# A change to a kernel

A Trainium2 kernel in raw Bass. Each change is traced through the code before it is run; then its result is given, and at the end why.

## The inputs

From the reference program:

~~~python
kernel_name = 'mk_hybrid_d2_jaxref_r8_174a96'
~~~

The reference program's inputs, by name, type and shape:

~~~text
L0_attn_a_x: float32 [2, 1024, 128]
L0_attn_a_Wq: float32 [1024, 128]
L0_attn_a_Wk: float32 [256, 128]
L0_attn_a_Wv: float32 [256, 128]
L0_attn_a_Wo: float32 [128, 1024]
L0_attn_a_qA: float32 [8, 128]
L0_attn_a_qB: float32 [1024, 8]
L0_attn_a_kA: float32 [8, 128]
L0_attn_a_kB: float32 [256, 8]
L0_attn_a_vA: float32 [8, 128]
L0_attn_a_vB: float32 [256, 8]
L0_attn_a_oA: float32 [8, 1024]
L0_attn_a_oB: float32 [128, 8]
L0_attn_b_Wq: float32 [128, 128]
L0_attn_b_bq: float32 [128]
L0_attn_b_Wk: float32 [128, 128]
L0_attn_b_bk: float32 [128]
L0_attn_b_Wv: float32 [128, 128]
L0_attn_b_bv: float32 [128]
L0_attn_b_Wo: float32 [128, 128]
L0_attn_b_bo: float32 [128]
L0_ffn_gate_query: float32 [16, 128]
L0_ffn_log_temp: float32 []
L0_ffn_w1: float32 [16, 128, 512]
L0_ffn_b1: float32 [16, 512]
L0_ffn_w2: float32 [16, 512, 128]
L0_ffn_b2: float32 [16, 128]
L1_attn_a_Wq: float32 [128, 128]
L1_attn_a_Wk: float32 [128, 128]
L1_attn_a_Wv: float32 [128, 128]
L1_attn_a_Wo: float32 [128, 128]
L1_attn_b_time_decay: float32 [128]
L1_attn_b_time_first: float32 [128]
L1_attn_b_time_mix_k: float32 [1, 1, 128]
L1_attn_b_time_mix_v: float32 [1, 1, 128]
L1_attn_b_time_mix_r: float32 [1, 1, 128]
L1_attn_b_W_key: float32 [128, 128]
L1_attn_b_W_value: float32 [128, 128]
L1_attn_b_W_receptance: float32 [128, 128]
L1_attn_b_W_output: float32 [128, 128]
L1_ffn_ln1_w: float32 [128]
L1_ffn_c_attn_w: float32 [128, 384]
L1_ffn_c_proj_w: float32 [128, 128]
L1_ffn_ln2_w: float32 [128]
L1_ffn_router_w: float32 [128, 8]
L1_ffn_w1: float32 [128, 2048]
L1_ffn_w2: float32 [2048, 128]
~~~

## The kernel

This version passes the check below. Parts that the changes do not touch are left out, as marked.

~~~python
from contextlib import ExitStack, contextmanager
import concourse.bass as bass
from concourse import mybir
import numpy as np
F32 = mybir.dt.float32
U32 = mybir.dt.uint32
BF16 = mybir.dt.bfloat16
F32R = mybir.dt.float32r
ALU = mybir.AluOpType
ACT = mybir.ActivationFunctionType
AX = mybir.AxisListType.X
P = 128
B, T = 2, 1024
NT = T // P
TT = B * NT
N = B * T
HALF = 512
MASKED = -1.0e30
NQ, NKV, HD, RANK = 16, 4, 64, 8
REP = NQ // NKV
# ... lines 21 to 43 left out
    S.nc.multi_engine_barrier(list(S.nc.engines), sems_to_clear=range(min(nums), max(nums) + 1))
# ... lines 45 to 63 left out
def layer_norm(S, src, wcol=None):
# ... lines 65 to 102 left out
def products(S, units):
    on_dve = [u.add_scale is not None or u.row_bias is not None or (n % 2 == 0 and u.func is None) for n, u in enumerate(units)]
    before = [sum(on_dve[:n + 1]) for n in range(len(units))]
    def used(u):
        return max(sl.stop for sl, _ in u.chains)
    with phase(S, 3) as (block, (bank_ready, dve_read, act_read)):
# ... lines 109 to 121 left out
        def _(dve):
            for n, u in enumerate(units):
# ... lines 124 to 126 left out
                bank = S.PS[0:u.rows, n % 4, 0:used(u)]
                if u.add_scale is not None:
                    dve.scalar_tensor_tensor(u.dst, bank, u.add_scale, u.dst, ALU.mult, ALU.add).then_inc(dve_read, 1)
                elif u.row_bias is not None:
                    dve.tensor_tensor(u.dst.rearrange("p (t c) -> p t c", c=P), bank.rearrange("p (t c) -> p t c", c=P),
                                      u.row_bias.unsqueeze(1).to_broadcast([P, HALF // P, P]), ALU.add).then_inc(dve_read, 1)
                elif u.scale is not None:
                    dve.tensor_scalar(u.dst, bank, u.scale, None, ALU.mult).then_inc(dve_read, 1)
                elif u.bias is not None:
                    dve.tensor_scalar(u.dst, bank, u.bias, None, ALU.add).then_inc(dve_read, 1)
                else:
                    dve.tensor_copy(u.dst, bank).then_inc(dve_read, 1)
        @block.scalar
        def _(act):
            for n, u in enumerate(units):
# ... lines 142 to 144 left out
                bank = S.PS[0:u.rows, n % 4, 0:used(u)]
                act.activation(u.dst, bank, u.func or (ACT.Identity if u.bias is not None else ACT.Copy),
                               bias=u.bias if u.bias is not None else 0.0,
                               scale=u.scale if u.scale is not None else 1.0).then_inc(act_read, 1)
def channel_units(S, w, dst, src=None, bias=None, func=None, scale=None):
# ... lines 150 to 152 left out
def token_units(S, w, dst, src=None, add_scale=None, bias=None):
    src = S.XTf if src is None else src
    units = []
# ... lines 156 to 167 left out
PBUFS, LAG = 4, 2
def row_jobs(nk):
    if nk(NT - 1) == 1:
        return [("window", (i,), side) for side in range(2) for i in range(4)], []
# ... lines 172 to 174 left out
def side_jobs(ng, nu, nk, use_max, lead):
    steps = [[] for _ in range(ng * nu + LAG + 5)]
# ... lines 177 to 179 left out
    if use_max:
        first, second = row_jobs(nk)
        for g in range(ng):
            jobs = [("rows", g, job) for job in first + second]
            whole = ("turn", g, (0, 1))
            if g >= lead:
                s0 = 1 + (g - lead) * nu
                late = 3 if g == lead and second else 0
                spread(jobs, s0 + late, max(1, nu - 2 - late))
                steps[s0 + max(1, nu - 3)].append(whole)
# ... lines 190 to 195 left out
    units = units_of(nk)
    for g in range(ng):
        for side in range(2):
            steps[1 + g * nu + last_unit(units, side) + LAG + 1].append(("divide", g, side))
# ... lines 200 to 202 left out
def four_heads(S, Q, K, V, AO, nk, tri, use_max, SLOTS):
    units, PS, nu, ng = units_of(nk), S.PS, len(units_of(nk)), B * NH // 4
    lead = 0 if not use_max else 2 if nu < 4 else 1
    steps = side_jobs(ng, nu, nk, use_max, lead)
# ... lines 207 to 211 left out
    pairs, ring = (2, (4, 5, 6)) if use_max else (3, (6,))
    rows_of_stack = 75 if use_max else 72
    keys = P * nk(NT - 1)
    n_load = 4 if keys == T else 6
    total = ng * nu
    second_batch = {(0, 1, 2)[i] if nu < 4 else (1, 4, 7)[i]: i for i in range(3)}
    chunks = [(split_b(x)[:, b, :], dst, b) for b in range(B) for x, dst in ((Q, S.q_parts), (K, S.k_parts))]
    def masked_units(U):
        return sum(meets(units[V % nu]) for V in range(U + 1))
    def meets(unit):
        side, kt, _ = unit
        return tri == "window" or 4 * side <= kt < 4 * side + 4
    def c_landed(e):
        return 64 * sum(f[1] % SLOTS == e[1] % SLOTS for f in turns[:turn_at[e] + 1])
    with phase(S, 27) as (block, sems):
        (cols_ready, exp_done, masked, pv_done, evicted, job_ready, job_read, split_done, c_split, c_copied,
         summed, part_done, rest_dve, rest_pool, zeroed, v_ready, ones_set) = sems[:17]
        stored, loaded, c_loaded = sems[17:19], sems[19:23], sems[23:27]
        def spare(e, w):
            return PS[:, ring[number[e] % len(ring)], 0:w]
        def c_psum(e):
            return spare(e, 64)[0:48 * len(e[2]), :].bitcast(BF16)
        def slot(g, i):
            return 4 * (g % SLOTS) + i
        @block.sync
        def _(sp):
            def load_group(g):
                b, h0 = divmod(4 * g, NH)
                if g >= SLOTS:
                    sp.wait_ge(cols_ready, 2 * nu * (g - SLOTS + 1))
                sp.wait_ge(stored[b], 16 * 6)
                at = slice(slot(g, 0), slot(g, 0) + 4)
                if keys == T:
                    sp.dma_start(S.Kst[0:72, at, :],
                                 S.k_parts[b, :, :, h0:h0 + 4, :].rearrange("j d h t -> (j d) h t").unsqueeze(0).to_broadcast([3, 24, 4, T])).then_inc(loaded[g % SLOTS], 16)
                else:
                    for copy in range(3):
                        sp.dma_start(S.Kst[24 * copy:24 * (copy + 1), at, :],
                                     S.k_parts[b, :, :, h0:h0 + 4, 0:keys].rearrange("j d h t -> (j d) h t")).then_inc(loaded[g % SLOTS], 16)
                for part in range(3):
                    sp.dma_start(S.Qst[24 * part:24 * (part + 1), at, :],
                                 S.q_parts[b, part, :, h0:h0 + 4, :].unsqueeze(0).to_broadcast([3, HD8, 4, T])).then_inc(loaded[g % SLOTS], 16)
            def load_c(e):
                k, g, sides = turn_at[e], e[1], e[2]
                w = 12 * len(sides)
                sp.wait_ge(c_copied, k + 1)
                for i in range(4):
                    sp.dma_start(S.Qst[72:75, slot(g, i), HALF * sides[0]:HALF * (sides[-1] + 1)],
                                 S.ct[w * i:w * (i + 1), k % 2, :]).then_inc(c_loaded[g % SLOTS], 16)
            if use_max:
                for row in range(72, 75):
                    sp.dma_start(S.Kst[row:row + 1, :, :], S.ones_b[0:4 * SLOTS * keys // P, :]).then_inc(ones_set, 16)
            def store_batch(b):
                for i in range(3):
                    for n in (2 * b, 2 * b + 1):
                        sp.wait_ge(part_done, 2 * i + n % 2 + 6 * b + 1)
                        sp.dma_start(chunks[n][1][b, i].rearrange("d h t -> h d t"), S.parts[:, n % 2, i, :]).then_inc(stored[b], 16)
            store_batch(0)
            for g in range(SLOTS):
                load_group(g)
            for e in turns:
                if e[1] < lead:
                    load_c(e)
            store_batch(1)
            for g in range(ng):
                for e in turns:
                    if e[1] == g + lead and g + lead >= lead:
                        load_c(e)
                if g + SLOTS < ng:
                    load_group(g + SLOTS)
        @block.tensor
        def _(pe):
            def cols(U, i):
                (g, u), n = divmod(U, nu), (4 * U + i) // 2
                side, kt, c0 = units[u]
                if i == 0 and u == 0:
                    pe.wait_ge(loaded[g % SLOTS], 16 * n_load * (g // SLOTS + 1))
                if i == 0 and use_max and kt == 0:
                    pe.wait_ge(c_loaded[g % SLOTS], c_landed(next(e for e in turns if e[1] == g and side in e[2])))
                    if U == 0:
                        pe.wait_ge(ones_set, 48)
                if i % 2 == 0 and n >= pairs:
                    pe.wait_ge(exp_done, n - pairs + 1)
                bank = 2 * (n % pairs) + i % 2
                m = pe.matmul(PS[:, bank, c0:HALF], S.Kst[0:rows_of_stack, slot(g, i), kt * P:(kt + 1) * P],
                              S.Qst[0:rows_of_stack, slot(g, i), side * HALF + c0:(side + 1) * HALF], start=True,
                              stop=not (use_max and meets(units[u])), skip_group_check=True)
                if use_max and meets(units[u]):
                    c1 = HALF if tri == "window" else c0 + P
                    m = pe.matmul(PS[:, bank, c0:c1], S.ident_b[:], S.tri_k[:, 0:c1 - c0], start=False,
                                  stop=True, skip_group_check=True)
                if i % 2:
                    m.then_inc(cols_ready, 1)
            def values(U):
                g, u = divmod(U, nu)
                side, kt, c0 = units[u]
                b, h0 = divmod(4 * g, NH)
                pe.wait_ge(exp_done, 2 * (U + 1))
                if u == 0 and h0 == 0:
                    pe.wait_ge(v_ready, b + 1)
                if not use_max and meets(units[u]):
                    pe.wait_ge(masked, masked_units(U))
                if kt == 0 and U:
                    pe.wait_ge(evicted, 2 * g + side)
                for i in range(4):
                    m = pe.matmul(PS[32 * i:32 * (i + 1), 7, c0:HALF], S.Vx[:, NT * b + kt, h0 + i, :],
                                  S.Pt[:, U % PBUFS, i, c0:HALF], start=kt == 0, stop=u == last_unit(units, side),
                                  skip_group_check=True)
                m.then_inc(pv_done, 1)
            def scores(e):
                _, g, (kind, heads, j) = e
                if number[e] == 0 or order[number[e] - 1][:2] != ("rows", g):
                    pe.wait_ge(loaded[g % SLOTS], 16 * n_load * (g // SLOTS + 1))
                bank = spare(e, HALF)
                def piece(i, jq, at, k0, k1, first):
                    return pe.matmul(bank[:, at:at + k1 - k0], S.Qst[0:72, slot(g, i), jq * P:(jq + 1) * P],
                                     S.Kst[0:72, slot(g, i), k0:k1], start=first, stop=False, skip_group_check=True)
                def hide(out):
                    return pe.matmul(out, S.ident_b[:], S.tri_q[:].unsqueeze(1).to_broadcast([P, out.shape[1], P]), start=False,
                                     stop=True, skip_group_check=True)
                i = heads[0]
                if kind == "full":
                    m = piece(i, j, 0, 0, HALF, True)
                    if j == 3:
                        m = hide(bank[:, 3 * P:].unsqueeze(1))
                elif kind == "tail":
                    piece(i, j, 0, HALF, T, True)
                    m = hide(bank[:, 3 * P:].unsqueeze(1))
                elif kind == "three":
                    k0 = (j - 2) * P
                    piece(i, j, 0, k0, k0 + 3 * P, True)
                    m = hide(bank[:, 2 * P:3 * P].unsqueeze(1))
                elif kind == "pairs":
                    piece(i, 1, 0, 0, 2 * P, True)
                    piece(i, 5, 2 * P, HALF, HALF + 2 * P, False)
                    m = hide(bank.rearrange("p (n c) -> p n c", n=2)[:, :, P:])
                elif kind == "quads":
                    for n, i in enumerate(heads):
                        piece(i, 0, 2 * P * n, 0, P, n == 0)
                        piece(i, 4, 2 * P * n + P, HALF, HALF + P, False)
                    m = hide(bank.rearrange("p (n c) -> p n c", n=4))
                else:
                    for n in range(4):
                        piece(i, 4 * j + n, P * n, 0, P, n == 0)
                    m = hide(bank.rearrange("p (n c) -> p n c", n=4))
                return m
            def side_job(e):
                n = number[e]
                if n >= len(ring):
                    pe.wait_ge(job_read, n - len(ring) + 1)
                if e[0] == "rows":
                    m = scores(e)
                elif e[0] == "turn":
                    pe.wait_ge(c_split, turn_at[e] + 1)
                    m = pe.transpose(c_psum(e), S.cs[:, turn_at[e] % 2, 0:48 * len(e[2])], S.ident_b[:])
                else:
                    out = 2 * e[1] + e[2]
                    pe.wait_ge(evicted, out + 1)
                    for t in range(4):
                        m = pe.transpose(spare(e, HALF)[:, t * P:(t + 1) * P], S.Oc[:, out % 2, t * P:(t + 1) * P], S.ident[:])
                m.then_inc(job_ready, 1)
            for s, events in enumerate(steps):
                U = s - 1
                mid = sum(e[0] == "rows" for e in events) // 2 if U >= 0 else 0
                if 0 <= U < total:
                    cols(U, 0)
                    cols(U, 1)
                for e in events[:mid]:
                    side_job(e)
                if 0 <= U - LAG < total:
                    values(U - LAG)
                if 0 <= U < total:
                    cols(U, 2)
                    cols(U, 3)
                for e in events[mid:]:
                    side_job(e)
        def evict(eng, V):
            (g, u), side = divmod(V, nu), units[V % nu][0]
            if u == last_unit(units, side):
                out = 2 * g + side
                eng.wait_ge(pv_done, V + 1)
                if out >= 2:
                    eng.wait_ge(job_read, number["divide", (out - 2) // 2, out % 2] + 1)
                if use_max:
                    eng.activation(S.Oc[:, out % 2, :], PS[:, 7, :], ACT.Copy).then_inc(evicted, 1)
                else:
                    eng.tensor_copy(S.Oc[:, out % 2, :], PS[:, 7, :]).then_inc(evicted, 1)
        @block.scalar
        def _(act):
            def parts(b, i):
                for n in (2 * b, 2 * b + 1):
                    if i:
                        if b == 0:
                            act.wait_ge(rest_dve, 2 * (i - 1) + n % 2 + 1)
                        else:
                            act.wait_ge(rest_pool, 2 * (i - 1) + n % 2 + 1)
                    elif b:
                        act.wait_ge(stored[0], 16 * 6)
                    act.activation(S.parts[:, n % 2, i, :], chunks[n][0], ACT.Copy).then_inc(part_done, 1)
            for i in range(3):
                parts(0, i)
            for s in range(1, total + LAG + 2):
                U = s - 1
                if U in second_batch:
                    parts(1, second_batch[U])
                for half in range(2):
                    if U < total:
                        side, kt, c0 = units[U % nu]
                        if U >= PBUFS and half == 0:
                            act.wait_ge(pv_done, U - PBUFS + 1)
                        n = 2 * U + half
                        act.wait_ge(cols_ready, n + 1)
                        bank = 2 * (n % pairs)
                        act.activation(S.Pt[:, U % PBUFS, 2 * half:2 * half + 2, c0:HALF], PS[:, bank:bank + 2, c0:HALF], ACT.Exp).then_inc(exp_done, 1)
                    if use_max and half == 0 and 0 <= U - LAG < total:
                        evict(act, U - LAG)
        @block.gpsimd
        def _(pool):
            pool.memset(S.Vx[:], 0.0).then_inc(zeroed, 1)
            pool.wait_ge(zeroed, 1)
            pool.memset(S.Vx[:, :, :, HD8:HD8 + 1], 1.0)
            for b in range(B):
                pool.tensor_copy(S.Vx[:, NT * b:NT * (b + 1), :, 0:HD8], V[:, b].rearrange("p t (h e) -> p t h e", e=HD8)).then_inc(v_ready, 1)
            for U in range(total):
                if U in second_batch:
                    i = second_batch[U]
                    for n in (2, 3):
                        pool.wait_ge(part_done, 6 + 2 * i + n % 2 + 1)
                        if i < 2:
                            x = chunks[n][0]
                            pool.tensor_tensor(x, x, S.parts[:, n % 2, i, :], ALU.subtract).then_inc(rest_pool, 1)
                side, kt, c0 = units[U % nu]
                if not use_max and meets(units[U % nu]):
                    pool.wait_ge(exp_done, 2 * (U + 1))
                    block_of = S.Pt[:, U % PBUFS, :, c0:c0 + P]
                    pool.affine_select(block_of, block_of, pattern=[[0, 4], [1, P]], compare_op=ALU.is_ge, fill=0.0, base=0,
                                       channel_multiplier=-1).then_inc(masked, 1)
        @block.vector
        def _(dve):
            own = Chain(dve, split_done)
            for i in range(2):
                for n in range(2):
                    dve.wait_ge(part_done, 2 * i + n + 1)
                    x = chunks[n][0]
                    dve.tensor_tensor(x, x, S.parts[:, n, i, :], ALU.subtract).then_inc(rest_dve, 1)
            def split_shift(e):
                k, g, sides = turn_at[e], e[1], e[2]
                dve.wait_ge(job_read, last_rows[e] + 1)
                if 1 in sides and nk(NT - 1) > 1:
                    later = S.nmax[:, g % 2, :, 4:8]
                    own.link(dve.tensor_tensor(later, later, S.nmax[:, g % 2, :, 8:12], ALU.min))
                x = S.nmax[:, g % 2, :, 4 * sides[0]:4 * sides[-1] + 4]
                out = S.cs[:, k % 2, 0:48 * len(sides)].rearrange("p (i a j) -> p i a j", i=4, a=3)
                for a in range(2):
                    own.link(dve.tensor_copy(out[:, :, a], x))
                    own.link(dve.tensor_tensor(x, x, out[:, :, a], ALU.subtract))
                dve.tensor_copy(out[:, :, 2], x).then_inc(c_split, 1)
            for s, events in enumerate(steps):
                V = s - 1 - LAG
                if not use_max and 0 <= V < total:
                    evict(dve, V)
                for e in events:
                    n, (what, g, job) = number[e], e
                    if what == "rows":
                        kind, heads, j = job
                        i = heads[0]
                        dve.wait_ge(job_ready, n + 1)
                        best = S.nmax[:, g % 2]
                        if kind == "full":
                            scores, out = spare(e, HALF), best[:, i, j:j + 1]
                        elif kind == "tail":
                            scores, out = spare(e, HALF), best[:, i, 11:12]
                        elif kind == "three":
                            at = j if j < 4 else j + 4
                            scores, out = spare(e, 3 * P), best[:, i, at:at + 1]
                        elif kind == "pairs":
                            scores, out = spare(e, HALF).rearrange("p (n k) -> p n k", n=2), best[:, i, 1:10:8]
                        elif kind == "quads":
                            scores, out = spare(e, HALF).rearrange("p (m n k) -> p m n k", m=2, n=2), best[:, i:i + 2, 0:9:8]
                        else:
                            scores, out = spare(e, HALF).rearrange("p (n k) -> p n k", n=4), best[:, i, 4 * j:4 * j + 4]
                        dve.tensor_reduce(out, scores, AX, ALU.max, negate=True).then_inc(job_read, 1)
                        for t in turns:
                            if last_rows[t] == n:
                                split_shift(t)
                    elif what == "turn":
                        k = turn_at[e]
                        dve.wait_ge(job_ready, n + 1)
                        if k >= 2:
                            dve.wait_ge(c_loaded[turns[k - 2][1] % SLOTS], c_landed(turns[k - 2]))
                        dve.tensor_copy(S.ct[0:48 * len(job), k % 2, :], c_psum(e)).then_inc(c_copied, 1)
                        dve.wait_ge(c_copied, k + 1)
                        dve.sem_inc(job_read, 1)
                    else:
                        side, (b, h0) = job, divmod(4 * g, NH)
                        out = 2 * g + side
                        dve.wait_ge(job_ready, n + 1)
                        bank = spare(e, HALF).rearrange("p (t i r) -> p t i r", i=4, r=32)
                        inv = S.rinv[:, out % 2]
                        dve.reciprocal(inv, bank[:, :, :, HD8]).then_inc(summed, 1)
                        dve.wait_ge(summed, out + 1)
                        t0 = NT * b + 4 * side
                        dve.tensor_tensor(AO[:, t0:t0 + 4, HD8 * h0:HD8 * (h0 + 4)].rearrange("p t (i d) -> p t i d", d=HD8),
                                          bank[:, :, :, 0:HD8], inv.unsqueeze(3).to_broadcast([P, 4, 4, HD8]),
                                          ALU.mult).then_inc(job_read, 1)
def turn_tokens(S, AO, OT):
    with phase(S, 3) as (block, (turned, dve_read, act_read)):
        @block.tensor
        def _(pe):
            for g in range(TT // 4):
                for k in range(4):
                    m = pe.transpose(S.PS[:, g, k * P:(k + 1) * P], AO[:, 4 * g + k, :], S.ident[:])
                m.then_inc(turned, 1)
        @block.vector
        def _(dve):
            for g in range(0, TT // 4, 2):
                dve.wait_ge(turned, g + 1)
                dve.tensor_copy(OT[:, g * HALF:(g + 1) * HALF], S.PS[:, g, :]).then_inc(dve_read, 1)
        @block.scalar
# ... lines 531 to 534 left out
def narrow_attention(S, Q, K, V, nk, tri, use_max):
    with ExitStack() as ctx:
        outer, S.ctx = S.ctx, ctx
        SLOTS = 4 if len(units_of(nk)) < 4 else 3
        S.Qst, S.Kst = S.sb("q_stack", [P, 4 * SLOTS, T], BF16), S.sb("k_stack", [P, 4 * SLOTS, P * nk(NT - 1)], BF16)
        S.Vx, S.parts = S.sb("v_ones", [P, TT, NH, 32]), S.sb("parts", [P, 2, 3, T], BF16)
        S.Pt, S.Oc, S.rinv = S.sb("probs", [P, PBUFS, 4, HALF]), S.sb("o_sum", [P, 2, HALF]), S.sb("sum_inv", [P, 2, 4, 4])
        S.nmax, S.cs, S.ct = S.sb("neg_max4", [P, 2, 4, 12]), S.sb("c_split4", [P, 2, 96], BF16), S.sb("c_turned4", [P, 2, P], BF16)
        AO = K.rearrange("p (t c) -> p t c", c=P)
        four_heads(S, Q, K, V.rearrange("p (b t c) -> p b t c", b=B, c=P), AO, nk, tri, use_max, SLOTS)
        turn_tokens(S, AO, Q)
        S.ctx = outer
# ... lines 547 to 550 left out
def wide_heads(S, Kh, Kl, V, OT):
    PS, total = S.PS, B * REP * NT
# ... lines 553 to 556 left out
    with phase(S, 10) as (block, (rows_ready, max_done, exp_done, inv_done, normed, turned, act_copied, dve_copied, pv_done, o_read)):
# ... lines 558 to 560 left out
        def _(pe):
            for s in range(total + NT + late + 1):
                if s < total:
# ... lines 564 to 567 left out
                    for c0 in (0, HALF):
                        pe.matmul(scores(s)[:, c0:c0 + HALF], q, Kh[:, b, c0:c0 + HALF], start=True, stop=False)
                        m = pe.matmul(scores(s)[:, c0:c0 + HALF], q, Kl[:, b, c0:c0 + HALF], start=False, stop=True)
                    m.then_inc(rows_ready, 1)
                t = s - NT - late
                if 0 <= t < total:
# ... lines 574 to 584 left out
                if 0 <= v < total:
# ... lines 586 to 591 left out
                    for a in range(2):
                        m = pe.matmul(PS[HD * a:HD * (a + 1), 6 + ps % 2, :], V[:, b, kt, :], S.Pc[:, v % 2, a, :], start=kt == 0,
                                      stop=kt == NT - 1, skip_group_check=True)
                    m.then_inc(pv_done, 1)
        @block.scalar
        def _(act):
            for s in range(total + NT + late + 2):
                t = s - NT - late
                if 0 <= t < total:
# ... lines 601 to 604 left out
                if s < total:
# ... lines 606 to 617 left out
        def _(dve):
            for s in range(total + NT + late):
                if s < total:
# ... lines 621 to 623 left out
                if 0 <= t < total:
# ... lines 625 to 629 left out
                if 0 <= r < total:
# ... lines 631 to 635 left out
        def _(pool):
            for s in range(total):
# ... lines 638 to 642 left out
        outer, S.ctx = S.ctx, ctx
        V = S.sb("l0a_v", [P, B, NT, HD])
        Kh, Kl = S.sb("l0a_kh", [P, B, T], F32R), S.sb("l0a_kl", [P, B, T], F32R)
        S.Qw = S.sb("l0a_qw", [P, B * REP, T], F32R)
        S.nmax4, S.rsum4, S.rinv4 = (S.sb(f"l0a_{x}", [P, 4]) for x in ("nmax", "rsum", "rinv"))
# ... lines 648 to 689 left out
        S.ctx = outer
def rope_project(S, x, jobs, cosT, sinT, t_cos, t_sin, t_sum, t_hi):
    units = [(job, n) for job in jobs for n in range(T // HALF)]
# ... lines 693 to 738 left out
def moe_l0(S, D):
    with ExitStack() as ctx:
        outer, S.ctx = S.ctx, ctx
# ... lines 742 to 762 left out
        PS = S.PS
        with phase(S, 9) as (block, (lg, dve_done, to_act, from_act, tp, bc, spread, columns, landed)):
# ... lines 765 to 822 left out
            def _(dve):
# ... lines 824 to 834 left out
                for it in range(SINK):
# ... lines 836 to 848 left out
                    ch.link(dve.scalar_tensor_tensor(lA[:], xA[:], LN_SERIES, lA[:], ALU.is_ge, ALU.mult))
# ... lines 850 to 947 left out
        units = []
# ... lines 949 to 956 left out
        S.ctx = outer
def attention_l0b(S, D):
    with ExitStack() as ctx:
        outer, S.ctx = S.ctx, ctx
        Q, K, V = (S.sb(f"l0b_{x}", [P, N]) for x in "qkv")
        w, bias = S.w["L0_attn_b"], S.b_rows
        with ExitStack() as S.ctx:
# ... lines 964 to 968 left out
            with phase(S, 9) as (block, (squared, summed, rooted, inverse, done, divided, turned, copied, halved)):
# ... lines 970 to 981 left out
                def _(dve):
                    ch = Chain(dve, done)
                    def total(c):
# ... lines 985 to 987 left out
                    total(0)
                    for c, (x, out) in enumerate(chunks):
                        if c < 3:
                            total(c + 1)
# ... lines 992 to 1012 left out
        S.ctx = ctx
        OT = narrow_attention(S, Q, K, V, lambda j: j + 1, "diag", False)
        products(S, token_units(S, w["o"], S.X, src=OT, add_scale=0.5))
        S.ctx = outer
def attention_l1a(S, D):
    with ExitStack() as ctx:
        outer, S.ctx = S.ctx, ctx
# ... lines 1020 to 1023 left out
        OT = narrow_attention(S, Q, K, V, lambda j: 1, "window", True)
        products(S, token_units(S, w["o"], S.X, src=OT, add_scale=1.0))
        S.ctx = outer
def block_l1(S, D):
    with ExitStack() as ctx:
        outer, S.ctx = S.ctx, ctx
# ... lines 1030 to 1034 left out
        layer_norm(S, Y, wcol=S.ln1[:])
# ... lines 1036 to 1043 left out
        S.ctx = ctx
        layer_norm(S, Y, wcol=S.ln2[:])
# ... lines 1046 to 1050 left out
        S.ctx = outer
def moe_l1(S, D, Y):
# ... lines 1053 to 1058 left out
    PS = S.PS
# ... lines 1060 to 1157 left out
        outer, S.ctx = S.ctx, ctx
# ... lines 1159 to 1192 left out
        products(S, [unit for name, dst, src in (("k", K, mix), ("v", V, A), ("r", R, Bc))
                     for unit in channel_units(S, S.w["rwkv"][name], dst, src=src, func=ACT.Sigmoid if name == "r" else None)])
# ... lines 1195 to 1248 left out
        S.ctx = outer
SQUARES = ["l0b_q", "l0b_k", "l0b_v", "l0b_o", "l1a_q", "l1a_k", "l1a_v", "l1a_o", "c_proj",
           "rw_k", "rw_v", "rw_r", "rw_o"]
PACKED = [(n, P) for n in SQUARES + ["ident", "hidden", "hidden_t", "group", "ones"]] + [
    ("c_attn", 3 * P), ("router", E1), ("gq", E0), ("ln1", 1), ("ln2", 1), ("tmix", 3),
    ("tdecay", 1), ("tfirst", 1), ("iota", T), ("tokid", NT)]
def program(nc, D, out, layers=range(8)):
    with ExitStack() as ctx:
        S = Stage(nc, ctx)
        S.X, S.XN = S.sb("x_res", [P, TT, P]), S.sb("x_norm", [P, TT, P])
        S.XTf = S.sb("x_norm_t", [P, N])
        S.stats, S.mv, S.rstd = S.sb("ln_stats", [P, TT, 6]), S.sb("ln_mv", [P, TT, 2]), S.sb("ln_rstd", [P, TT])
        S.PS = ctx.enter_context(nc.psum_tensor("psum_banks", [P, 8, HALF], F32))
        packed, c0, at = S.sb("packed", [P, sum(w for _, w in PACKED)]), 0, {}
        for name, w in PACKED:
            at[name], c0 = packed[:, c0:c0 + w], c0 + w
        S.ident, S.group, S.ones, S.iota, S.tokid = (at[x] for x in ("ident", "group", "ones", "iota", "tokid"))
        S.ln1, S.ln2, S.tmix, S.tdecay, S.tfirst = (at[x] for x in ("ln1", "ln2", "tmix", "tdecay", "tfirst"))
        S.gq = at["gq"]
        S.ident_b, S.ones_b, S.tri_q = (S.sb(x, [P, P], BF16) for x in ("ident_b", "ones_b", "tri_q"))
        S.tri_k = S.sb("tri_k", [P, HALF], BF16)
        S.w = {"L0_attn_b": {x: at[f"l0b_{x}"] for x in "qkvo"}, "L1_attn_a": {x: at[f"l1a_{x}"] for x in "qkvo"},
               "c_attn": at["c_attn"], "c_proj": at["c_proj"], "router": at["router"],
               "rwkv": {x: at[f"rw_{x}"] for x in "kvro"}}
        S.b_rows = S.sb("b_rows", [P, 4, P])
        S.ltemp = S.sb("ltemp", [P, 1])
        S.q_parts, S.k_parts = (nc.dram_tensor(n, (B, 3, HD8, NH, T), BF16).ap() for n in ("q_parts", "k_parts"))
# ... lines 1276 to 1278 left out
        with phase(S, 1) as (block, (narrowed,)):
            @block.vector
            def _(dve):
                dve.memset(S.ones_b[:], 1.0)
                dve.tensor_copy(S.ident_b[:], S.ident[:])
                dve.tensor_copy(S.tri_q[:], at["hidden"])
                dve.tensor_copy(S.tri_k.rearrange("p (r q) -> p r q", q=P), at["hidden_t"].unsqueeze(1).to_broadcast([P, 4, P]))
# ... lines 1286 to 1359 left out
~~~

## The check

Each version is built for the chip and then run in the instruction-level simulator with its race detector on. The run must end, and the outputs must be finite and agree with the reference within bounds. A version can fail by a data race, a semaphore race, a deadlock, NaN or inf, wrong values, a read of memory that it has not written, or a refusal by the build. The simulator fills memory that was never written with NaN and refuses most reads of bytes that still belong to an earlier tile.

## Change 1, to the kernel above

~~~diff
--- before.py
+++ after.py
@@ -295,11 +295,7 @@
                 bank = 2 * (n % pairs) + i % 2
                 m = pe.matmul(PS[:, bank, c0:HALF], S.Kst[0:rows_of_stack, slot(g, i), kt * P:(kt + 1) * P],
                               S.Qst[0:rows_of_stack, slot(g, i), side * HALF + c0:(side + 1) * HALF], start=True,
-                              stop=not (use_max and meets(units[u])), skip_group_check=True)
-                if use_max and meets(units[u]):
-                    c1 = HALF if tri == "window" else c0 + P
-                    m = pe.matmul(PS[:, bank, c0:c1], S.ident_b[:], S.tri_k[:, 0:c1 - c0], start=False,
-                                  stop=True, skip_group_check=True)
+                              stop=True, skip_group_check=True)
                 if i % 2:
                     m.then_inc(cols_ready, 1)
             def values(U):
@@ -309,7 +305,7 @@
                 pe.wait_ge(exp_done, 2 * (U + 1))
                 if u == 0 and h0 == 0:
                     pe.wait_ge(v_ready, b + 1)
-                if not use_max and meets(units[u]):
+                if meets(units[u]):
                     pe.wait_ge(masked, masked_units(U))
                 if kt == 0 and U:
                     pe.wait_ge(evicted, 2 * g + side)
@@ -441,10 +437,11 @@
                             x = chunks[n][0]
                             pool.tensor_tensor(x, x, S.parts[:, n % 2, i, :], ALU.subtract).then_inc(rest_pool, 1)
                 side, kt, c0 = units[U % nu]
-                if not use_max and meets(units[U % nu]):
+                if meets(units[U % nu]):
+                    n = 4 if tri == "window" else 1
                     pool.wait_ge(exp_done, 2 * (U + 1))
-                    block_of = S.Pt[:, U % PBUFS, :, c0:c0 + P]
-                    pool.affine_select(block_of, block_of, pattern=[[0, 4], [1, P]], compare_op=ALU.is_ge, fill=0.0, base=0,
+                    block_of = S.Pt[:, U % PBUFS, :, c0:c0 + n * P].rearrange("p i (n q) -> p i n q", q=P)
+                    pool.affine_select(block_of, block_of, pattern=[[0, 4], [0, n], [1, P]], compare_op=ALU.is_ge, fill=0.0, base=0,
                                        channel_multiplier=-1).then_inc(masked, 1)
         @block.vector
         def _(dve):
~~~

### Trace

1. The hunks.
- Hunk 1, `cols`: removes the `ident_b` x `tri_k` matmul that accumulated into the score banks `2 * (n % pairs) + i % 2`; the score matmul gets `stop=True` and becomes the carrier of `cols_ready`.
- Hunk 2, `values`: the wait on `masked` now also runs with `use_max`.
- Hunk 3, GpSimd block: `affine_select` on `S.Pt` now also runs with `use_max`; new `n` (4 or 1); width `c0:c0 + n * P`; a 4-D view and a three-entry pattern; wait on `exp_done`, increment of `masked`.

2. Calls affected. `attention_l0b` passes `"diag", False`: `n = 1`, the same bytes `c0:c0 + P` with one extra unit dim, and the same waits as before. `attention_l1a` passes `lambda j: 1, "window", True`: `meets` is always true, `keys = P * nk(NT - 1)` = 128, `pairs = 2`. With one key tile and two sides the units are (0, 0, c0) and (1, 0, c0); `c0 + 4 * P` must fit in HALF = 512, and the old `S.tri_k[:, 0:c1 - c0]` with four 128-wide copies lines up with c0 = 0. `units_of` and `NH` are left out; the `nu < 4` branches agree with nu = 2, `lead = 2`, `SLOTS = 4`. The old branch `c1 = ... else c0 + P` points to a causal `use_max` call, whose call site is not printed.

3. What hunk 1 removes. The removed block holds no wait. `m.then_inc(cols_ready, 1)` sits on the score matmul of i = 1 and i = 3, still two increments per U. Is bank `2 * (n % pairs)` (i = 0) complete when the increment of i = 1 fires? The Trainium skill, page "PSUM — Partial Sum Buffer", states that matmuls start and complete in program order, so it is. Each bank now gets one `start=True` matmul, with no accumulation left to depend on written-bits.

4. Semaphore `masked`, window call, nu = 2. `masked_units(U)` = U + 1. Pool: U = 0 waits `exp_done >= 2`, increments to 1; U = 1 waits 4, increments to 2; U = 5 waits 12, gives 6; the last U = total - 1 waits `2 * total`, gives total. PE `values(U)` waits `masked >= U + 1`. GpSimd is the only incrementer, so each value has one meaning.

5. Deadlock? `exp_done >= 2(U + 1)` needs `cols_ready >= 2U + 2`, issued by PE in step s = U + 1; `values(U)` comes in step U + 3 (`LAG = 2`). The act wait `pv_done >= U - PBUFS + 1` needs `values(U - 4)`, which needs only mask U - 4. The other pool waits: `second_batch` = {0: 0, 1: 1, 2: 2}. Pool at U = 0 waits `part_done` 7 and 8, given by `parts(1, 0)` after `stored[0] >= 96`; at U = 1 it waits 9 and 10, given by `parts(1, 1)` after `rest_pool` 1 and 2, which pool raised at U = 0 before its mask. New coupling: pool's U = 1 subtractions follow mask 0, which needs the two exps of U = 0; act issues those before `parts(1, 1)`. At U = 2 act's `parts(1, 2)` waits `rest_pool` 3 and 4, which follow mask 0 and `part_done` 9, 10, all earlier. No cycle forms.

6. Races on `S.Pt`. Slot `U % 4`. Act writes both halves, then `exp_done` reaches 2(U + 1); pool rewrites in place after `pool.wait_ge(exp_done, 2 * (U + 1))`; PE reads after `pe.wait_ge(masked, masked_units(U))`. Reuse: exp of U = 4 overwrites slot 0 after `pv_done >= 1`, which follows `values(0)`, which followed `masked >= 1`. Consecutive pool selects touch different slots. `evict(act, ...)` and bank 7 keep their waits. Every access is chained.

7. Legality and indices. `S.Pt` is fp32 SBUF, which GpSimd may address. The view is [128, 4, n, 128]; the pattern counts 4, n, 128 match it. Steps 0, 0, 1 with `channel_multiplier=-1` give q - p >= 0: key partition p is kept where p <= q inside every 128 block. That is the repetition that `tri_k` has (`to_broadcast([P, 4, P])` of `hidden_t`); the contents of `hidden_t` are made in lines left out. For window, all 512 columns were written by exp. Reusing the name `n` is harmless: `for n in (2, 3)` rebinds it.

8. The value that reaches exp. Rows 72:75 of `Qst` hold the three bf16 parts of `nmax`, rows 72:75 of `Kst` hold ones, so the score matmul yields s(k, q) - max(q). How is max(q) formed? In `scores`, the window case runs `piece(...)` four times and then `hide(bank.rearrange(...))`, which adds `tri_q`; `tensor_reduce(..., ALU.max, negate=True)` follows. The maximum is therefore taken over visible keys only. Before, hidden entries received the `tri_k` term (`MASKED = -1.0e30` by its name and use) before `ACT.Exp`, and exp gave 0. Now hidden entries enter `ACT.Exp` as s(hidden) - max(visible), which has no upper bound of 0.

9. Can that overflow? fp32 exp overflows above about 88.7. For query q = 0 of a block one key is visible and 127 are hidden, so the argument is max over 127 scores minus one score. For q = 64 the maximum covers 65 keys and the excess is smaller. For q = 127 nothing is hidden. The worst case recurs in each of 8 tiles, each head and both batches. The sizes of the scores are not printed. The code gives evidence of them: Q and K are each split into three bf16 parts with all nine products (72 rows), the shift is split into three parts, and a whole extra pass of score matmuls computes the maxima. The `use_max=False` path, which masks after exp, is used only in `attention_l0b`, whose semaphores `squared, summed, rooted, inverse, divided` indicate normalised operands. The split of methods follows exactly the need: bounded scores mask afterwards, unbounded scores mask before. That marks an excess above 88 as probable in the `use_max` calls.

10. Fate of an inf. `S.Pt` would hold inf at hidden entries after the act write. `affine_select` with `fill=0.0` replaces them by selection, not by multiplication, so PE, which waits on `masked`, reads zeros. Visible entries are at most exp(0) = 1, and the ones column gives a sum of about 1 or more, so `reciprocal` stays finite. The outputs would be right; the exposure is the inf in the activation's output and the select's input, and the check lists NaN or inf on the way as a failure.

11. Weighing. Synchronisation, slots, shapes and mask geometry close in steps 3 to 7. One fault remains: `ACT.Exp` on unmasked hidden scores shifted by a visible-only maximum. It does not depend on the schedule, only on the data. If no hidden score exceeds its row's visible maximum by 88.7, the version passes, the riskiest access being the in-place select closed by `pe.wait_ge(masked, masked_units(U))`. The kernel's own handling of these scores makes overflow the more likely case, so the forecast is inf in `S.Pt` at an exp of a `use_max` call.

Verdict before the run: it produces NaN or inf (chance of passing: 42 in 100).

### Result

The version produced NaN or inf.

~~~text
NonfiniteError: dt.float32@psum_banks_set:[[4096, 128], [1, 1024]]_acted has 1534 nonfinite elements, 1.17034912109375%
~~~

## Trying a fix

Step 9 found it, with steps 8 and 10. `psum_banks_set` over 1024 columns is `PS[:, bank:bank + 2, c0:HALF]` at c0 = 0; 1534 of 131072 results overflow. The exponent needs an upper bound: `ACT` can clamp at zero, sparing visible scores and leaving masking to GpSimd.

~~~diff
--- before.py
+++ after.py
@@ -224,8 +224,8 @@
     def c_landed(e):
         return 64 * sum(f[1] % SLOTS == e[1] % SLOTS for f in turns[:turn_at[e] + 1])
-    with phase(S, 27) as (block, sems):
+    with phase(S, 28) as (block, sems):
         (cols_ready, exp_done, masked, pv_done, evicted, job_ready, job_read, split_done, c_split, c_copied,
          summed, part_done, rest_dve, rest_pool, zeroed, v_ready, ones_set) = sems[:17]
-        stored, loaded, c_loaded = sems[17:19], sems[19:23], sems[23:27]
+        stored, loaded, c_loaded, clamped = sems[17:19], sems[19:23], sems[23:27], sems[27]
         def spare(e, w):
             return PS[:, ring[number[e] % len(ring)], 0:w]
@@ -419,5 +419,11 @@
                         act.wait_ge(cols_ready, n + 1)
                         bank = 2 * (n % pairs)
-                        act.activation(S.Pt[:, U % PBUFS, 2 * half:2 * half + 2, c0:HALF], PS[:, bank:bank + 2, c0:HALF], ACT.Exp).then_inc(exp_done, 1)
+                        probs, shifted = S.Pt[:, U % PBUFS, 2 * half:2 * half + 2, c0:HALF], PS[:, bank:bank + 2, c0:HALF]
+                        if use_max:
+                            act.activation(probs, shifted, ACT.Relu, scale=-1.0).then_inc(clamped, 1)
+                            act.wait_ge(clamped, n + 1)
+                            act.activation(probs, probs, ACT.Exp, scale=-1.0).then_inc(exp_done, 1)
+                        else:
+                            act.activation(probs, shifted, ACT.Exp).then_inc(exp_done, 1)
                     if use_max and half == 0 and 0 <= U - LAG < total:
                         evict(act, U - LAG)
~~~

Exp now gets -relu(-x) = min(x, 0), so no result exceeds about 1. A visible score moves only when rounding put it above zero. The wait on `clamped` orders the in-place pass, and `exp_done` still follows the PSUM read, so bank and slot reuse stay covered. Remaining risks are the 28th semaphore, since `phase` is not printed, and a fault in the window select that the overflow hid. Both seem small. Chance of passing: 88 in 100.

The patched version was refused by the build.

~~~text
IndexError: list index out of range
  line 1292, in program: stages[n](S, D)
  line 1017, in attention_l0b: OT = narrow_attention(S, Q, K, V, lambda j: j + 1, "diag", False)
  line 547, in narrow_attention: four_heads(S, Q, K, V.rearrange("p (b t c) -> p b t c", b=B, c=P), AO, nk, tri, use_max, SLOTS)
  line 229, in four_heads: stored, loaded, c_loaded, clamped = sems[17:19], sems[19:23], sems[23:27], sems[27]
~~~

### A second try, on top of the first

The overflow cause was not tested: the first patch fell short in its semaphore. The build stops at `sems[27]` in `four_heads`, on the first call, from `attention_l0b`; `phase(S, 28)` gave a list with no index 27, likely because its left-out lines draw on a fixed store of 27. All 27 names are taken, so here the clamp shares one. `rest_dve` gets four DVE increments (i = 0, 1 and n = 0, 1). Its only waits are the scalar engine's in `parts(0, 1)` and `parts(0, 2)`, for 1 to 4, and all precede the loop with the exps. Increments by the scalar engine in that loop therefore follow every existing wait. After the Relu of index n the count is 4 + n + 1, so the in-place Exp waits for n + 5. A shared DMA semaphore would mix steps of 16 and 1.

~~~diff
--- before.py
+++ after.py
@@ -224,8 +224,8 @@
     def c_landed(e):
         return 64 * sum(f[1] % SLOTS == e[1] % SLOTS for f in turns[:turn_at[e] + 1])
-    with phase(S, 28) as (block, sems):
+    with phase(S, 27) as (block, sems):
         (cols_ready, exp_done, masked, pv_done, evicted, job_ready, job_read, split_done, c_split, c_copied,
          summed, part_done, rest_dve, rest_pool, zeroed, v_ready, ones_set) = sems[:17]
-        stored, loaded, c_loaded, clamped = sems[17:19], sems[19:23], sems[23:27], sems[27]
+        stored, loaded, c_loaded = sems[17:19], sems[19:23], sems[23:27]
         def spare(e, w):
             return PS[:, ring[number[e] % len(ring)], 0:w]
@@ -421,6 +421,6 @@
                         probs, shifted = S.Pt[:, U % PBUFS, 2 * half:2 * half + 2, c0:HALF], PS[:, bank:bank + 2, c0:HALF]
                         if use_max:
-                            act.activation(probs, shifted, ACT.Relu, scale=-1.0).then_inc(clamped, 1)
-                            act.wait_ge(clamped, n + 1)
+                            act.activation(probs, shifted, ACT.Relu, scale=-1.0).then_inc(rest_dve, 1)
+                            act.wait_ge(rest_dve, n + 5)
                             act.activation(probs, probs, ACT.Exp, scale=-1.0).then_inc(exp_done, 1)
                         else:
~~~

The phase asks for 27 semaphores again, and the clamp is unchanged: Exp receives min(x, 0). Every wait for n + 5 needs the four DVE increments, already seen, and all Relu increments so far, so it has one meaning and cannot deadlock. New risk is an objection to two engines raising `rest_dve`; their increments are ordered by the wait for 4. The mask select in the window call has still to prove its values. Chance of passing: 87 in 100.

The patched version passed the check.

The run confirms the clamp, the shared `rest_dve` and, with the clamp in place, the window select's values; it was simulated, and the patched version was not run on a chip. This cures the fault: hidden entries reach exp at or below zero. All of the change stays. In the `use_max` calls the patch adds one activation and one wait per pair of banks, and the banks are released only at `exp_done`, which follows the Exp although the Relu is the last bank read. That `phase` has a fixed store of 27 was a guess at left-out lines.

## Why change 1 failed

The rule comes from the message: a nonfinite result of an activation stops the run, even where a later instruction would replace it. In the passing kernel the `S.ident_b` by `S.tri_k` matmul, likely carrying `MASKED`, pushed the hidden scores far down before the same exp read them.

On a chip the `fill=0.0` select would likely overwrite the overflowed entries before `values` reads them, but this is not run.

The trace in hindsight. No correction is needed at step 8, which decided the case. The result settles the doubt of steps 9 and 11: the excess does pass the overflow point. The passing run of the patched version bears this out, since bounding the exponent was enough, and it supports steps 4 to 7 on the `masked` order and the select in the window call.

Several steps rested on left-out lines. Steps 2, 4 and 5 took nu = 2 and c0 = 0 without `units_of`; the width in the first message agrees with c0 = 0. Steps 7 to 9 assumed the contents of `hidden_t` and `hidden`, from which `tri_k` and `tri_q` are copied; they are not printed. Step 9 guessed the score sizes, and its "only in `attention_l0b`" covers printed calls alone. Step 10's "The outputs would be right" is not run for a version in which exp overflows.

To carry over. When a softmax mask moves from before exp to after it, check which keys the subtracted maximum covers. If it covers visible keys only, the hidden scores have no bound at exp and can overflow before the later select clears them.
